# A change to a kernel

A Trainium2 kernel in raw Bass. Each change is traced through the code before it is run; then its result is given, and at the end why.

## The inputs

From the reference program:

~~~python
kernel_name = 'mk_prb_d1_jaxref_r4_4b6281'
~~~

The reference program's inputs, by name, type and shape:

~~~text
L0_attn_hidden_states: float32 [1, 2048, 512]
L0_attn_in_proj_w: float32 [2048, 512]
L0_attn_conv_w: float32 [1024, 4]
L0_attn_conv_b: float32 [1024]
L0_attn_x_proj_w: float32 [64, 1024]
L0_attn_dt_proj_w: float32 [1024, 32]
L0_attn_dt_proj_b: float32 [1024]
L0_attn_A: float32 [1024, 16]
L0_attn_D: float32 [1024]
L0_attn_out_proj_w: float32 [512, 1024]
L0_ffn_gate_w: float32 [64, 512]
L0_ffn_w_gate: float32 [64, 512, 352]
L0_ffn_w_up: float32 [64, 512, 352]
L0_ffn_w_down: float32 [64, 352, 512]
L0_ffn_sw_gate: float32 [512, 704]
L0_ffn_sw_up: float32 [512, 704]
L0_ffn_sw_down: float32 [704, 512]
~~~

## The kernel

This version passes the check below. Parts that the changes do not touch are left out, as marked.

~~~python
from contextlib import ExitStack
import concourse.bass as bass
from concourse import mybir
F32 = mybir.dt.float32
I32 = mybir.dt.int32
U32 = mybir.dt.uint32
F32R = mybir.dt.float32r
ALU = mybir.AluOpType
ACT = mybir.ActivationFunctionType
AX = mybir.AxisListType.X
P = 128
T, H = 2048, 512
KH = H // P
CH = 512
NCH = T // CH
TJ = CH // P
DI, NS, RANK, TAPS = 1024, 16, 32, 4
ND = DI // P
STEPS = NCH * ND
E, TOPK, CAP, I = 64, 6, 64, 352
NP = E // 2
# ... lines 22 to 25 left out
XS = H + E
ROWS = T + CAP
GS = 2
NG = NS // GS
EPS = 1e-5
HD = P // 2
NB = 4
DB = P // NB
# ... lines 34 to 42 stand in the diff
    with ExitStack() as ctx:
        def sb(name, shape, dt=F32):
            return ctx.enter_context(nc.sbuf_tensor(name, shape, dt))
        def ps(name, shape):
            return ctx.enter_context(nc.psum_tensor(name, shape, F32))
        def sem(name):
            return ctx.enter_context(nc.semaphore(name))
        ssm, ident, gidx, sidx = keep["ssm"], keep["ident"], keep["gidx"], keep["sidx"]
# ... lines 51 to 78 left out
        sioi = sb("slot_iota_i", [E, CAP], I32)
        sio = sb("slot_iota", [E, CAP])
        eq = tile_in.wu[:, :, :, :].rearrange("p a k i -> p (a k i)")[:, 0:TOPK * TJ * E].rearrange("p (k n) -> p k n", k=TOPK)
        chosen = sb("chosen", [P, TJ, E])
        val = sb("rank_if_chosen", [P, TJ, E])
        V = sb("rank_candidates", [E, CAP + CH])
        lst = sb("slot_rank", [E, CAP])
        lt1 = sb("slot_tmp1", [E, CAP])
# ... lines 87 to 92 stand in the diff
        sz = sb("silu_gate", [P, 2, CH])
        pT = ps("p_xT", [P, KH, CH])
        pL = ps("p_logits_ssm", [2 * E, CH])
        pIn = [ps(f"p_in{b}", [P, CH]) for b in range(2)]
        pS = ps("p_small", [P, CH])
# ... lines 98 to 104 stand in the diff
        s_xT, s_xnT = sem("xT_in_psum"), sem("xnT_ready")
        s_lps, s_lT, s_lg = sem("logitsT_in_psum"), sem("logitsT_ready"), sem("logits_in_psum")
        s_sh, s_ex, s_sc = sem("shift_ready"), sem("exp_ready"), sem("scores_ready")
# ... lines 108 to 114 left out
        s_z, s_zd = sem("zeros_set"), sem("zeros_stored")
        s_dve, s_halo = sem("vector_chain"), sem("halo_moved")
        s_lid, s_lps2, s_idx = sem("lists_ready"), sem("lists_in_psum"), sem("lists_stored")
# ... lines 118 to 128 left out
        def _(sp):
# ... lines 130 to 142 left out
            sp.wait_ge(s_z, 1)
# ... lines 144 to 151 stand in the diff
                    sp.dma_start(io["sz_d"][ND * c + d], sz[:, d % 2, :]).then_inc(s_szs[d % 2], 16)
            for c in range(NCH):
                sp.wait_ge(s_xnT, c + 1)
                sp.dma_start(io["xnT_d"][c], xnT[:, :, :]).then_inc(s_xTs, 16)
                sp.wait_ge(s_sc, c + 1)
# ... lines 157 to 168 left out
                sp.dma_start(io["xt_d"][0:STEPS].rearrange("(c d) p t -> c p d t", d=ND)[c], xt[:, :, :]).then_inc(s_xts, 16)
                sp.wait_ge(s_ssm, c + 1)
                for h in range(2):
                    own = slice(c * CH + h * CH // 2, c * CH + (h + 1) * CH // 2)
                    sp.dma_start(io["ts_d"][c][:, h * CH // 2:(h + 1) * CH // 2], ssm[E * h:E * h + RANK, :]).then_inc(s_bcs, 16)
                    sp.dma_start(io["bc_d"][:, own], ssm[E * h + RANK:E * h + E, :]).then_inc(s_bcs, 16)
# ... lines 175 to 187 left out
            for b in range(2):
                sp.wait_ge(s_szs[b], 16 * STEPS // 2)
            sp.wait_ge(s_zd, 16 * (1 + 2 * T // P))
# ... lines 191 to 195 left out
        def _(pool):
            pool.memset(zero[:, :], 0.0).then_inc(s_z, 1)
            pool.memset(ident[:, :], 0.0).then_inc(s_ident, 1)
            pool.memset(mhalf[:, :], -0.5).then_inc(s_const, 1)
            pool.wait_ge(s_ident, 1)
            pool.affine_select(out=ident[:, :], in_=ident[:, :], compare_op=ALU.not_equal, fill=1.0, base=0,
                               pattern=[[-1, P]], channel_multiplier=1).then_inc(s_ident, 1)
            pool.iota(eioi[:, :, :], [[0, TJ], [1, E]], base=0, channel_multiplier=0).then_inc(s_const, 1)
            pool.iota(tioi[:, :], [[-P, NCH * TJ]], base=T, channel_multiplier=-1).then_inc(s_const, 1)
            pool.iota(sioi[:, :], [[1, CAP]], base=0, channel_multiplier=0).then_inc(s_const, 1)
# ... lines 206 to 211 left out
            def w_lo(c, n):
                half, d = order[n]
# ... lines 214 to 225 left out
            pool.tensor_tensor(sel[:, :], ident[:, 0:P // 2], ident[:, P // 2:P], ALU.add).then_inc(keep["s_sel"], 1)
            pool.wait_ge(keep["s_sel"], 2)
            pool.tensor_tensor(sel4[:, :], sel[:, 0:DB], sel[:, DB:HD], ALU.add).then_inc(keep["s_sel"], 1)
# ... lines 229 to 238 left out
        def _(dve):
# ... lines 240 to 251 left out
            def ln_stats(c):
# ... lines 253 to 259 left out
                dve.tensor_scalar(vare[:, :], mv[:, :, 1], EPS, None, ALU.add).then_inc(s_var, 1)
# ... lines 261 to 276 left out
            def softmax_shift(c):
# ... lines 278 to 280 left out
                dve.tensor_tensor(sh[:, :, :], lg, mx[:, :].unsqueeze(2).to_broadcast([P, TJ, E]), ALU.subtract).then_inc(s_sh, 1)
            def scores(c):
# ... lines 283 to 287 left out
                dve.tensor_tensor(xs[:, :, H:XS], ex[:, :, :], rs[:, :].unsqueeze(2).to_broadcast([P, TJ, E]), ALU.mult).then_inc(s_sc, 1)
                dve.wait_ge(s_sc, c + 1)
# ... lines 290 to 296 left out
            def ranks(c):
# ... lines 298 to 305 left out
                dve.tensor_tensor(val[:, :, :], chosen[:, :, :],
                                  tio[:, c * TJ:c * TJ + TJ].unsqueeze(2).to_broadcast([P, TJ, E]), ALU.mult).then_inc(s_val, 1)
            def search(c, part):
# ... lines 309 to 316 left out
                if part == SEARCHES - 1 and c < NCH - 1:
                    settled()
                    dve.tensor_copy(V[:, 0:CAP], lst[:, :]).then_inc(s_list, 1)
# ... lines 320 to 324 left out
            for c in range(NCH):
                last = c == NCH - 1
# ... lines 327 to 350 left out
                if last:
# ... lines 352 to 354 left out
            chain(dve.tensor_tensor(lt1[:, :], lst[:, :], sio[:, :], ALU.add))
# ... lines 356 to 358 left out
            chain(dve.scalar_tensor_tensor(lidx[:, :], sio[:, :], float(T), lt2[:, :], ALU.add, ALU.subtract))
# ... lines 360 to 365 stand in the diff
            dve.tensor_copy(sidx[:, 1:], pL_scatter).then_inc(s_idx, 1)
            dve.tensor_copy(sidx[:, 0:1], pL_scatter[:, 0:1]).then_inc(s_idx, 1)
            dve.wait_ge(s_idx, 4)
        @block.scalar
        def _(act):
            act.wait_ge(s_w, 64)
            def w_hi(c, n):
# ... lines 373 to 375 left out
                half, d = order[n]
# ... lines 377 to 379 left out
                act.activation(wp[0][:, n % 2, :], win[:, tile, :], ACT.Copy).then_inc(s_whi, 1)
            def take_xT(c):
# ... lines 382 to 384 left out
                act.activation(xnT[:, :, :], pT[:, :, :], ACT.Copy).then_inc(s_xnT, 1)
                act.activation(xp[0][:, c % 2, :, :], pT[:, :, :], ACT.Copy).then_inc(s_xhi, 1)
# ... lines 387 to 395 left out
            def silu_gate(c, d):
# ... lines 397 to 400 left out
                act.activation(sz[:, d % 2, :], pIn[bank["gate", d]][:, :], ACT.Silu).then_inc(s_sz, 1)
            def take_V(c):
# ... lines 403 to 405 left out
                act.activation(V[:, CAP:], pV, ACT.Copy).then_inc(s_V, 1)
            def take_BT(c):
                act.wait_ge(s_btps, c + 1)
                act.activation(BT[:, c * BTC:c * BTC + BTC].rearrange("p (j n) -> p j n", j=JD),
                               pT[:, 0, 0:JD * E].rearrange("p (j e) -> p j e", j=JD)[:, :, RANK:RANK + NS], ACT.Copy).then_inc(s_bt, 1)
# ... lines 411 to 413 left out
            for c in range(NCH):
                act.wait_ge(s_conv, ND * c + ND)
                act.activation(xr[:, :, 0:TAPS - 1], xr[:, :, CH:CH + TAPS - 1], ACT.Copy).then_inc(s_halo, 1)
# ... lines 417 to 421 left out
                act.activation(lT[:, :], pL[:, 0:CH // 2], ACT.Copy).then_inc(s_lT, 1)
# ... lines 423 to 458 left out
                act.activation(ssm[:, :], pL[:, 0:CH // 2], ACT.Copy).then_inc(s_ssm, 1)
            take_BT(NCH - 1)
        @block.tensor
        def _(pe):
# ... lines 463 to 481 left out
            def in_proj(c, n):
                half, d = order[n]
# ... lines 484 to 491 left out
                ins.then_inc(s_in if half == "x" else s_zps, 1)
# ... lines 493 to 519 left out
            for c in range(NCH):
# ... lines 521 to 537 left out
                    turn_ranks(c)
# ... lines 539 to 547 stand in the diff
            return ctx.enter_context(nc.sbuf_tensor(name, shape, dt))
        def ps(name, shape):
            return ctx.enter_context(nc.psum_tensor(name, shape, F32))
        def sem(name):
            return ctx.enter_context(nc.semaphore(name))
        ident, sel, sel4, gidx, sidx = keep["ident"], keep["sel"], keep["sel4"], keep["gidx"], keep["sidx"]
        diag, Cb, A, Dp, dtb = keep["diag"], keep["C"], keep["A"], keep["D"], keep["dt_b"]
        tile_in, BT, load_C, load_xT = keep["tile_in"], keep["BT"], keep["load_C"], keep["load_xT"]
        wdt, ts, xa = tile_in.wdt, tile_in.ts, tile_in.xa
# ... lines 557 to 563 stand in the diff
        zl = sb("dt_ln", [P, CH])
        dts = sb("dt_rows", [P, CH])
        dtr = sb("dt_blocks", [P, 2, NB, CH])
        dtx = sb("dt_x", [P, CH])
        dtxT = sb("dt_x_T", [P, JD * P])
        dA = sb("dA", [P, NBUF, GS, CH])
        hb = sb("state", [P, NBUF, GS, CH])
        hc = [sb("h_times_C", [P, NB, GS, CH])[:, :, :, :], Cb[:, ND:, :].rearrange("p (b s) t -> p b s t", s=GS)]
        carry = sb("state_carry", [P, ND + STEPS, NS])
        xg = sb("tokens_of_pair", [P, XS])
        xgT = sb("tokens_T", [P, KH, P])
# ... lines 575 to 577 left out
        wsc = sb("score_of_slot", [P, STEPS + 2])
        gi = sb("gather_rows", [P, 2], I32)
# ... lines 580 to 582 left out
        pM = ps("p_dt", [P, CH])
        s_wd = sem("w_down_loaded")
# ... lines 585 to 593 stand in the diff
        s_se, s_hg = sem("sigmoid_parts"), sem("silu_g_ready")
        s_xTps, s_xT, s_gps, s_ups, s_sg, s_hh, s_hTps, s_hT, s_yps, s_yo = (
# ... lines 596 to 603 left out
        def _(sp):
            sp.sem_inc(s_gst, 32)
            sp.sem_inc(s_sz, 16)
            def load_wd(i):
# ... lines 608 to 618 stand in the diff
            load_wd(0)
            for i in range(STEPS):
                c, d = i // ND, i % ND
                sp.wait_ge(s_dtps, i + 2)
                if i + 2 < STEPS:
# ... lines 624 to 631 left out
                sp.wait_ge(s_hc, NG * ND * c + 5)
# ... lines 633 to 636 left out
                sp.wait_ge(s_dA, NG * i + 1)
                spread_dt(i + 1)
                sp.wait_ge(s_g, i + 1)
                sp.dma_start(sz[:, :], io["sz_d"][i]).then_inc(s_sz, 16)
                sp.dma_start(io["g_d"][i], gb[:, 1 - i % 2, :]).then_inc(s_gst, 16)
# ... lines 642 to 647 left out
                if i + 2 < STEPS:
# ... lines 649 to 651 left out
                sp.wait_ge(s_yps, i + 2)
# ... lines 653 to 690 stand in the diff
                    c = 2 * cc + cp
                    with pool.Fori(0, ND // 2) as j:
                        for u in range(2):
                            i = ND * c + (2 * j + u)
# ... lines 695 to 700 stand in the diff
                                                   Cb[:, NM * cp + GS * m:NM * cp + GS * m + GS, :], ALU.mult).then_inc(s_hc, 1)
                                if g == GATHER_AT:
                                    pool.wait_ge(s_xT, i + 1)
                                    gather(i + 1, 1 - u)
# ... lines 705 to 711 stand in the diff
            for t in (carry[:, :, :], hb[:, :, :, CH - 1], pY[:, :], pG[:, :]):
                dve.memset(t, 0.0).then_inc(s_c0, 1)
# ... lines 714 to 725 stand in the diff
                dve.wait_ge(s_sz, 16 * n + 16)
# ... lines 727 to 732 left out
            dve.sem_inc(s_hh, 1)
            with dve.Fori(0, NCH) as c:
                with dve.Fori(0, ND // 2) as j:
                    for u in range(2):
                        i = ND * c + (2 * j + u)
                        for g in range(NG):
                            dve.wait_ge(s_hc, NG * i + (g + 1))
                            dve.wait_ge(s_cry, NG * i + (g + 1))
                            dve.wait_ge(s_dA, NG * i + (g + 1))
                            dve.wait_ge(s_bps, NG * i + (g + 2))
                            for s in range(GS):
                                n = GS * g + s
                                ins = dve.tensor_tensor_scan(
                                    hb[:, g % NBUF, s, :], dA[:, g % NBUF, s, :],
                                    pB[:, g % 2, :].rearrange("p (t s) -> p s t", s=GS)[:, s, :],
                                    carry[:, bass.ds(i, 1), n:n + 1].rearrange("p a b -> p (a b)"), ALU.mult, ALU.add)
                            ins.then_inc(s_scan, 1)
# ... lines 750 to 756 stand in the diff
                                dve.wait_ge(s_hTps, i + 1)
                                dve.tensor_tensor(hh[:, :], sg[:, :], pG[:, 0:I], ALU.mult).then_inc(s_hg, 1)
                            if g == HH_AT + 1:
                                dve.wait_ge(s_ups, i + 2)
                                dve.wait_ge(s_hg, i + 1)
                                dve.tensor_tensor(hh[:, :], hh[:, :], pU[:, 0:I], ALU.mult).then_inc(s_hh, 1)
            gate(STEPS, 1)
        @block.scalar
        def _(act):
            act.preload_act_table_set("natural_log_exp_and_others")
            act.wait_ge(s_par, 48)
            def softplus_parts(n, d):
                act.wait_ge(s_dtps, n + 1)
                b = dtb[:, d:d + 1] if isinstance(d, int) else dtb[:, bass.ds(d, 1)]
                act.activation(zl[:, :], pM[:, :], ACT.Abs, bias=b).then_inc(s_za, 1)
                act.wait_ge(s_za, n + 1)
                act.sem_inc(s_past, 1)
                act.activation(pM[:, :], pM[:, :], ACT.Relu, bias=b).then_inc(s_zr, 1)
                act.activation(zl[:, :], zl[:, :], ACT.Exp, scale=-1.0).then_inc(s_ze, 1)
            def softplus_log(n):
# ... lines 777 to 790 stand in the diff
                act.wait_ge(s_dxTps, n + 1)
                if used is not None:
                    act.wait_ge(s_bps, used)
                own = slice(part * HD, part * HD + HD)
                act.activation(dtxT[:, :].rearrange("p (j d) -> p j d", j=JD)[:, :, own],
                               pM[:, :].rearrange("p (j d) -> p j d", j=JD)[:, :, own], ACT.Copy).then_inc(s_dxT[part], 1)
# ... lines 797 to 827 stand in the diff
                            ins.then_inc(s_dA, 1)
                            if g == 0:
                                act.wait_ge(s_sum, 2 * i + 1)
                                act.wait_ge(s_xa, 16 * i + 16)
                                x_times_D(u, Dp[:, bass.ds(d, 1)])
                            if g == 1:
                                take_dtxT(i, 1, NG * i + 1)
                            if g == WEIGHT_AT:
                                weight_outputs(i, u)
                                act.wait_ge(s_xTps, i + 1)
                                for a in range(2):
                                    r = slice(CAP * a, CAP * a + CAP)
                                    act.activation(wsc[r, bass.ds(i + 2, 1)], xg[r, bass.ds(i + (H + NP * a), 1)], ACT.Copy)
                                act.activation(xgT[:, :, :].rearrange("p k s -> p (k s)"), pU[:, :], ACT.Copy).then_inc(s_xT, 1)
# ... lines 842 to 847 stand in the diff
                            if g == SILU_AT + 1:
                                take_hT(i)
                                act.wait_ge(s_se, 2 * i + 1)
# ... lines 851 to 865 stand in the diff
                        steps(2 * cc + cp, cp, j)
            weight_outputs(STEPS, 0)
            take_hT(STEPS)
            weight_outputs(STEPS + 1, 1)
        @block.tensor
        def _(pe):
# ... lines 872 to 876 left out
            def dt_proj(n):
                pe.wait_ge(s_wdt, 32 * n + 32)
                pe.matmul(pM[:, :], wdt[:, :], ts[:, :], start=True, stop=True).then_inc(s_dtps, 1)
            def tokens_T(n):
                pe.wait_ge(s_xg, 16 * n + 16)
                xgk = xg[:, 0:H].rearrange("s (p k) -> s k p", k=KH)
                for k in range(KH):
                    ins = pe.transpose(pU[:, k * P:(k + 1) * P], xgk[:, k, :], ident[:, :])
# ... lines 885 to 890 stand in the diff
            def gate_or_up(pX, w, ks, s_done):
                for k in ks:
                    for a in range(2):
                        r = slice(CAP * a, CAP * a + CAP)
# ... lines 895 to 897 left out
            def transpose_h(n):
                pe.wait_ge(s_hh, n + 1)
# ... lines 900 to 910 left out
            def dBx(i, cp, g):
                pe.wait_ge(s_scan, NG * i + (g + 3))
# ... lines 913 to 915 left out
                for j in range(JD):
                    for half in range(2):
                        k = slice(HD * half, HD * half + HD)
                        for p in range(NB):
                            at = (p % 2 * NM + GS * m) * HD
# ... lines 921 to 924 left out
            def skip(i):
                pe.wait_ge(s_g, i + 1)
                pe.wait_ge(s_xD, i + 1)
                for b in range(NB):
                    own = slice(DB * b, DB * b + DB)
                    pe.matmul(pY[own, :], ident[:, own], xD[:, :], start=True, stop=False, skip_group_check=True)
            def sum_states(i, m, steps_ago):
                pe.wait_ge(s_hc, NG * i + (NB * m + 8 - NG * steps_ago))
                for s in range(GS):
                    for b in range(NB):
                        ins = pe.matmul(pY[DB * b:DB * b + DB, :], sel4[:, :], hc[m][:, b, s, :],
                                        start=False, stop=m == 1 and s == GS - 1, skip_group_check=True)
# ... lines 937 to 943 stand in the diff
                    c = 2 * cc + cp
                    with pe.Fori(0, ND) as d:
                        i = ND * c + d
# ... lines 947 to 952 stand in the diff
                        pe.wait_ge(s_xT, i + 1)
# ... lines 954 to 961 left out
                        pe.wait_ge(s_wu, 16 * i + 16)
# ... lines 963 to 978 stand in the diff
            down(STEPS)
def stage3(nc, io, keep):
    with ExitStack() as ctx:
        def sb(name, shape, dt=F32):
            return ctx.enter_context(nc.sbuf_tensor(name, shape, dt))
        def ps(name, shape):
            return ctx.enter_context(nc.psum_tensor(name, shape, F32))
        def sem(name):
            return ctx.enter_context(nc.semaphore(name))
# ... lines 988 to 1003 left out
        pO = [ps(f"p_out{b}", [P, H]) for b in range(TJ)]
# ... lines 1005 to 1010 left out
        s_past = sem("wait_passed3")
# ... lines 1012 to 1018 stand in the diff
        NK = ND + NI
        tiles = [(gc[:, d, :], wo[:, d, :], P) for d in range(ND)] + [(hs[0:n, m, :], swd[m][0:n, :], n) for m, n in enumerate(rows)]
        block = ctx.enter_context(nc.Block())
        @block.sync
        def _(sp):
            for c in range(1, NCH):
                keep["load_xT"](sp, c)
            for m, n in enumerate(rows):
# ... lines 1027 to 1034 stand in the diff
                sp.wait_ge(s_kused, NK * c + 2)
                sp.dma_start(gc[:, :, :], g_v[c]).then_inc(s_gc, 16)
# ... lines 1037 to 1039 left out
                sp.dma_start(xc[:, bass.ds(TJ * c, TJ), :], x_v[c]).then_inc(s_xc, 16)
                sp.dma_start(ma[:, :, :], ma_v[c]).then_inc(s_xc, 16)
                sp.dma_start(mb[:, :, :], mb_v[c]).then_inc(s_xc, 16)
# ... lines 1043 to 1048 left out
        def _(pool):
            pool.sem_inc(s_base, 1)
            def residuals(c):
                pool.wait_ge(s_xc, 48 * c + 48)
                pool.tensor_tensor(ma[:, :, :], ma[:, :, :], mb[:, :, :], ALU.add).then_inc(s_p1, 1)
                pool.wait_ge(s_p1, c + 1)
                own = slice(TJ * c, TJ * c + TJ) if isinstance(c, int) else bass.ds(TJ * c, TJ)
                pool.tensor_tensor(xc[:, own, :], xc[:, own, :], ma[:, :, :], ALU.add).then_inc(s_base, 1)
            with pool.Fori(0, NCH - 1) as c:
                residuals(c)
                pool.wait_ge(s_xhi, c + 2)
                pool.tensor_tensor(xlo[:, :, :], xT[:, bass.ds(KH * c + KH, KH), :], xhi[:, :, :], ALU.subtract).then_inc(s_xlo, 1)
            residuals(NCH - 1)
        @block.vector
        def _(dve):
# ... lines 1064 to 1067 left out
            def w_lo(tile, m):
                for a, w in enumerate((swg, swu)):
                    dve.wait_ge(s_whi, 2 * tile + (a + 1))
                    dve.tensor_tensor(wp[1][:, m % 2, a, :, 0:rows[m]], w[:, :, m * P:m * P + rows[m]],
                                      wp[0][:, m % 2, a, :, 0:rows[m]], ALU.subtract).then_inc(s_wlo, 1)
# ... lines 1073 to 1079 left out
            with dve.Fori(0, NCH) as c:
# ... lines 1081 to 1089 left out
                for j in range(TJ):
# ... lines 1091 to 1095 left out
                    dve.tensor_tensor(res[:, j % 2, :], xc[:, bass.ds(TJ * c + j, 1), :].rearrange("p a h -> p (a h)"), pO[j][:, :], ALU.add).then_inc(s_res, 1)
        @block.scalar
        def _(act):
            def x_hi(c):
                own = slice(0, KH) if isinstance(c, int) else bass.ds(KH * c, KH)
                if not isinstance(c, int):
                    act.wait_ge(keep["s_xT3"], 16 * NCH)
                act.activation(xhi[:, :, :], xT[:, own, :], ACT.Copy).then_inc(s_xhi, 1)
# ... lines 1104 to 1106 left out
            def w_hi(m):
                for a, w in enumerate((swg, swu)):
                    act.activation(wp[0][:, m % 2, a, :, 0:rows[m]], w[:, :, m * P:m * P + rows[m]], ACT.Copy).then_inc(s_whi, 1)
# ... lines 1110 to 1119 left out
            def k_hi(c, k):
# ... lines 1121 to 1124 left out
                    act.wait_ge(s_hs, NI * c + (k - ND + 3))
# ... lines 1126 to 1133 stand in the diff
                    k_hi(c, k)
# ... lines 1135 to 1167 left out
class TileInputs:
    def __init__(self, nc, io, ctx):
        sb = lambda name, shape: ctx.enter_context(nc.sbuf_tensor(name, shape, F32))
        self.io = io
# ... lines 1172 to 1180 left out
    def load_xa(self, sp, i):
        sp.dma_start(self.xa[:, i % 2, :], self.io["xt_d"][i]).then_inc(self.s_xa, 16)
# ... lines 1183 to 1189 left out
def layer_kernel(nc, io):
    with ExitStack() as ctx:
        sb = lambda name, shape, dt=F32: ctx.enter_context(nc.sbuf_tensor(name, shape, dt))
        sem = lambda name: ctx.enter_context(nc.semaphore(name))
        keep = {
            "ident": sb("identity", [P, P]),
            "sel": sb("half_identity", [P, HD]),
# ... lines 1197 to 1203 stand in the diff
            "D": sb("D_par", [P, 2 * ND]),
# ... lines 1205 to 1208 left out
            "s_diag": sem("diagonals_ready"),
# ... lines 1210 to 1217 stand in the diff
            m, own = a // 2, slice(c * CH, c * CH + CH)
            for p in (2 * (a % 2), 2 * (a % 2) + 1):
                row = NS + NM * p + m
                sp.dma_start(keep["C"][p * DB:p * DB + DB, NM * (c % 2) + m, :], io["bc_d"][row:row + 1, own].to_broadcast([DB, CH])).then_inc(keep["s_C"], 16)
        def load_xT(sp, c):
            sp.dma_start(keep["C"][:, KH * c:KH * c + KH, :], io["xnT_d"][c]).then_inc(keep["s_xT3"], 16)
        keep.update(load_C=load_C, load_xT=load_xT)
        with ExitStack() as first:
            keep["ssm"] = first.enter_context(nc.sbuf_tensor("x_proj_out", [2 * E, CH // 2], F32))
            stage1(nc, io, keep)
# ... lines 1228 to 1234 stand in the diff
def kernel(**inputs):
# ... lines 1236 to 1239 left out
    tiled = lambda a: np.ascontiguousarray(a.reshape(-1, P, a.shape[-1]).transpose(1, 0, 2))
    wi = v["in_proj_w"]
    wdt = np.ascontiguousarray(v["dt_proj_w"].T.reshape(RANK, ND, P).transpose(1, 0, 2))
    col = lambda a: np.ascontiguousarray(a.reshape(ND, P).T)
# ... lines 1244 to 1247 left out
    arrays = {
# ... lines 1249 to 1255 left out
        "A": v["A"].reshape(ND, NB, DB, NM // GS, GS, NB).transpose(5, 2, 0, 3, 1, 4).reshape(P, ND, NS),
        "D": np.concatenate([col(v["D"])] * 2, axis=1),
        "w_out": tiled(v["out_proj_w"].T),
        "w_router": tiled(v["gate_w"].T),
# ... lines 1260 to 1262 left out
    }
# ... lines 1264 to 1270 stand in the diff
    io["out"] = nc.dram_tensor("out", (T, H), F32, kind="ExternalOutput").ap()
    layer_kernel(nc, io)
    r = run_bass_kernel_spmd(nc, [{f"in_{k}": a for k, a in arrays.items()}], core_ids=[0])
    return r.results[0]["out"].reshape(1, T, H)
~~~

## The check

Each version is built for the chip and then run in the instruction-level simulator with its race detector on. The run must end, and the outputs must be finite and agree with the reference within bounds. A version can fail by a data race, a semaphore race, a deadlock, NaN or inf, wrong values, a read of memory that it has not written, or a refusal by the build. The simulator fills memory that was never written with NaN and refuses most reads of bytes that still belong to an earlier tile.

## Change 1, to the kernel above

~~~diff
--- before.py
+++ after.py
@@ -34,9 +34,9 @@
 NM = NS // NB
 JD = 4
 BTC = JD * NS
-GATHER_AT, SCATTER_AT = 0, 2
-DT_AT, HH_AT = 2, 4
-WEIGHT_AT, SOFTPLUS_AT, SILU_AT, DT_COPY_AT = 2, 3, 4, 6
+GATHER_AT, SCATTER_AT = 0, 4
+DT_AT, GATE_AT, HH_AT = 1, 3, 5
+WEIGHT_AT, SOFTPLUS_AT, SILU_AT, DT_COPY_AT, DIAG_AT = 2, 3, 4, 5, 6
 NBUF = 4
 assert NP == STEPS
 def stage1(nc, io, keep):
@@ -87,6 +87,7 @@
         lt2 = sb("slot_tmp2", [E, CAP])
         lidx = sb("slot_token", [E, CAP])
         lid2 = sb("slot_token_pairs", [NP, 2 * CAP])
+        lid2s = sb("slot_token_sums", [NP, 2 * CAP])
         xr = sb("conv_in", [P, ND, CH + TAPS - 1])
         xt = sb("conv_out", [P, ND, CH])
         zero = sb("zeros", [P, XS])
@@ -98,7 +99,7 @@
         lg = pS[:, 0:TJ * E].rearrange("p (j e) -> p j e", j=TJ)
         pV = pS[0:E, :]
         pL_gather = pIn[0][:, 0:NP]
-        pL_scatter = pIn[1][0:CAP, 0:E]
+        pL_scatter = pIn[1][:, 0:NP]
         s_x, s_w = sem("x_loaded"), sem("weights_loaded")
         s_const, s_ident = sem("constants_set"), sem("identity_set")
         s_var, s_rstd, s_xn = sem("var_ready"), sem("rstd_ready"), sem("xn_ready")
@@ -144,8 +145,8 @@
             sp.dma_start(io["xn_d"][T:ROWS, :], zero[0:CAP, :]).then_inc(s_zd, 16)
             def clear_sums(n):
                 rows = slice(n * P, (n + 1) * P)
-                sp.dma_start(io["moe_a"][rows, :], zero[:, 0:H]).then_inc(s_zd, 16)
-                sp.dma_start(io["moe_b"][rows, :], zero[:, 0:H]).then_inc(s_zd, 16)
+                for a in range(2):
+                    sp.dma_start(io["moe"][a * ROWS:(a + 1) * ROWS, :][rows, :], zero[:, 0:H]).then_inc(s_zd, 16)
             def store_gates(c, tiles):
                 for d in tiles:
                     sp.wait_ge(s_sz, ND * c + d + 1)
@@ -360,6 +361,8 @@
             settled()
             dve.tensor_copy(lid2[:, 0:CAP], lidx[0:NP, :]).then_inc(s_lid, 1)
             dve.tensor_copy(lid2[:, CAP:2 * CAP], lidx[NP:E, :]).then_inc(s_lid, 1)
+            dve.tensor_copy(lid2s[:, 0:CAP], lidx[0:NP, :]).then_inc(s_lid, 1)
+            dve.tensor_scalar(lid2s[:, CAP:2 * CAP], lidx[NP:E, :], float(ROWS), None, ALU.add).then_inc(s_lid, 1)
             dve.wait_ge(s_lps2, 1)
             dve.tensor_copy(gidx[:, 0:NP], pL_gather).then_inc(s_idx, 1)
             dve.tensor_copy(gidx[:, NP:], pL_gather[:, 0:1]).then_inc(s_idx, 1)
@@ -539,9 +542,9 @@
                 token_halves(c, wxp, xt, ND, s_xt, s_sps)
             turn_BC(NCH - 1)
             pe.wait_ge(s_sz, ND * NCH)
-            pe.wait_ge(s_lid, 2)
+            pe.wait_ge(s_lid, 4)
             pe.transpose(pL_gather, lid2[:, :], ident[0:NP, 0:NP])
-            pe.transpose(pL_scatter, lidx[:, :], ident[0:E, 0:E]).then_inc(s_lps2, 1)
+            pe.transpose(pL_scatter, lid2s[:, :], ident[0:NP, 0:NP]).then_inc(s_lps2, 1)
 def stage2(nc, io, keep):
     with ExitStack() as ctx:
         def sb(name, shape, dt=F32):
@@ -557,7 +560,7 @@
         s_par, s_xa, s_wdt, s_diag, s_C = keep["s_par"], tile_in.s_xa, tile_in.s_wdt, keep["s_diag"], keep["s_C"]
         wg, wu, s_wg, s_wu = tile_in.wg, tile_in.wu, tile_in.s_wg, tile_in.s_wu
         gb, yo, si = (keep[n] for n in ("gated", "expert_y", "scatter_rows"))
-        s_gst, s_sa, s_sb = keep["s_gst"], keep["s_sa"], keep["s_sb"]
+        s_gst, s_sc = keep["s_gst"], keep["s_sc"]
         wd = sb("w_down_pair", [P, 2, len(IK), H])
         sz = sb("silu_gate_tile", [P, CH])
         xD = sb("x_times_D", [P, CH])
@@ -585,9 +588,10 @@
         s_xg = sem("tokens_gathered")
         s_yz = sem("zero_rows_set")
         s_gi, s_si = sem("gather_rows_set"), sem("scatter_rows_set")
-        s_dtps, s_za, s_zr, s_ze, s_zl, s_dt, s_dtc, s_dtr = (
+        s_dtps, s_za, s_zr, s_ze, s_zl, s_dt, s_dtc = (
             sem("dt_in_psum"), sem("dt_abs_ready"), sem("dt_relu_ready"), sem("dt_exp_ready"), sem("dt_ln_ready"),
-            sem("dt_ready"), sem("dt_copied"), sem("dt_blocks_loaded"))
+            sem("dt_ready"), sem("dt_copied"))
+        s_dtr = [sem(f"dt_block{b}_loaded") for b in range(NB)]
         s_dtx, s_dxTps, s_dxT = sem("dtx_ready"), sem("dtxT_in_psum"), [sem(f"dtxT_ready{h}") for h in range(2)]
         s_bps, s_dA, s_scan, s_hc, s_sum, s_cry = (sem("dBx_in_psum"), sem("dA_ready"), sem("scan_done"), sem("hc_ready"),
                                                    sem("hc_summed"), sem("carry_saved"))
@@ -608,11 +612,10 @@
                 for m, (at, k) in enumerate(IK):
                     sp.dma_start(wd[0:k, :, m, :], io["w_down"][i][:, at:at + k, :].rearrange("a p h -> p a h")).then_inc(s_wd, 16)
             def spread_dt(n):
-                sp.wait_ge(s_dt, n + 1)
+                sp.wait_ge(s_dtc, n + 1)
                 for b in range(NB):
                     for p in range(NB):
-                        if p != b:
-                            sp.dma_start(dtr[DB * p:DB * p + DB, n % 2, b, :], dts[DB * b:DB * b + DB, :]).then_inc(s_dtr, 16)
+                        sp.dma_start(dtr[DB * p:DB * p + DB, n % 2, b, :], dts[DB * b:DB * b + DB, :]).then_inc(s_dtr[b], 16)
             sp.wait_ge(s_dtps, 1)
             tile_in.load_dt(sp, 1)
             spread_dt(0)
@@ -653,38 +656,35 @@
                 load_wd(i + 1)
             sp.wait_ge(s_g, STEPS + 1)
             sp.dma_start(io["g_d"][STEPS], gb[:, 1, :]).then_inc(s_gst, 16)
-            sp.wait_ge(s_dtr, 16 * NB * (NB - 1) * (STEPS + 1))
+            for b in range(NB):
+                sp.wait_ge(s_dtr[b], 16 * NB * (STEPS + 1))
         @block.gpsimd
         def _(pool):
             pool.memset(yo[:, :, :], 0.0).then_inc(s_yz, 1)
             for t in (hh[:, :], wsc[:, :], sz[:, :], hc[0], hc[1]):
                 pool.memset(t, 0.0).then_inc(s_c0, 1)
-            pool.iota(si[:, :, :], [[0, 2], [0, 2]], base=T, channel_multiplier=1).then_inc(s_si, 1)
+            pool.iota(si[:, :], [[0, 2]], base=T, channel_multiplier=1).then_inc(s_si, 1)
             pool.wait_ge(s_yz, 1)
-            for half in range(2):
-                own = slice(half * CAP // 2, (half + 1) * CAP // 2)
-                pool.dma_start(io["moe_a"][T:ROWS, :][own, :], yo[own, 0, :]).then_inc(s_sa, 16)
-                pool.dma_start(io["moe_b"][T:ROWS, :][own, :], yo[own, 0, :]).then_inc(s_sb, 16)
+            for a in range(2):
+                pool.dma_start(io["moe"][a * ROWS + T:(a + 1) * ROWS, :], yo[0:CAP, 0, :]).then_inc(s_sc, 16)
+            def gather_rows(n, u):
+                pool.tensor_copy(gi[:, u:u + 1], gidx[:, n:n + 1] if isinstance(n, int) else gidx[:, bass.ds(n, 1)]).then_inc(s_gi, 1)
             def gather(n, u):
-                pool.tensor_copy(gi[:, u:u + 1], gidx[:, n:n + 1] if isinstance(n, int) else gidx[:, bass.ds(n, 1)]).then_inc(s_gi, 1)
                 pool.wait_ge(s_gi, n + 1)
                 pool.sem_inc(s_past, 1)
                 pool.indirect_dma_start(xg[:, :], None, io["xn_d"],
                                         bass.IndirectOffsetOnAxis(ap=gi[:, u:u + 1].bitcast(U32), axis=0)).then_inc(s_xg, 16)
-            def scatter(n, u, last=False):
+            def scatter_rows(n, u):
+                pool.wait_ge(s_sc, 16 * n + 16)
+                pool.tensor_copy(si[:, u:u + 1], sidx[:, n - 1:n] if isinstance(n, int) else sidx[:, bass.ds(n - 1, 1)]).then_inc(s_si, 1)
+            def scatter(n, u):
                 pool.wait_ge(s_yo, n + 1)
-                pool.wait_ge(s_sa, 16 * n + 32)
-                pool.wait_ge(s_sb, 16 * n + 32)
-                if not last:
-                    for a in range(2):
-                        at = n + NP * a
-                        col = sidx[:, at:at + 1] if isinstance(n, int) else sidx[:, bass.ds(at, 1)]
-                        pool.tensor_copy(si[:, 1 - u, a:a + 1], col).then_inc(s_si, 1)
-                pool.wait_ge(s_si, 2 * n + (1 if last else 3))
+                pool.wait_ge(s_sc, 16 * n + 32)
+                pool.wait_ge(s_si, n + 1)
                 pool.sem_inc(s_past, 1)
-                for a, (acc, s_s) in enumerate(((io["moe_a"], s_sa), (io["moe_b"], s_sb))):
-                    pool.indirect_dma_start(acc, bass.IndirectOffsetOnAxis(ap=si[:, u, a:a + 1].bitcast(U32), axis=0),
-                                            yo[CAP * a:CAP * a + CAP, u, :], None, compute_op=ALU.add).then_inc(s_s, 16)
+                pool.indirect_dma_start(io["moe"], bass.IndirectOffsetOnAxis(ap=si[:, u:u + 1].bitcast(U32), axis=0),
+                                        yo[:, u, :], None, compute_op=ALU.add).then_inc(s_sc, 16)
+            gather_rows(0, 0)
             gather(0, 0)
             with pool.Fori(0, NCH // 2) as cc:
                 for cp in range(2):
@@ -695,6 +695,10 @@
                             pool.wait_ge(s_C, 32 * ND * c + 32 * ND)
                             for g in range(NG):
                                 m, b, q = g // NB, g % NB, g % NBUF
+                                if g == GATHER_AT:
+                                    gather_rows(i + 1, 1 - u)
+                                if g == SCATTER_AT:
+                                    scatter_rows(i + 1, 1 - u)
                                 pool.wait_ge(s_sum, 2 * i + (m + 1))
                                 pool.wait_ge(s_scan, NG * i + (g + 5))
                                 pool.tensor_tensor(hc[m][:, b, :, :], hb[:, q, :, :],
@@ -705,7 +709,8 @@
                                 if g == SCATTER_AT:
                                     scatter(i, u)
             scatter(STEPS, 0)
-            scatter(STEPS + 1, 1, last=True)
+            scatter_rows(STEPS + 1, 1)
+            scatter(STEPS + 1, 1)
         @block.vector
         def _(dve):
             dve.sem_inc(s_scan, 4)
@@ -714,12 +719,12 @@
             dve.wait_ge(s_par, 48)
             def next_dt(n):
                 dve.wait_ge(s_zl, n + 1)
-                dve.tensor_tensor(dts[:, :], pM[:, :], zl[:, :], ALU.add).then_inc(s_dt, 1)
+                dve.tensor_tensor(pM[:, :], pM[:, :], zl[:, :], ALU.add).then_inc(s_dt, 1)
             def next_dtx(n, u):
                 dve.wait_ge(s_xa, 32 if isinstance(n, int) else 16 * n + 16)
                 dve.wait_ge(s_dt, n + 1)
                 by_row = "p (i j r) -> p i j r"
-                dve.tensor_tensor(dtx[:, :].rearrange("p (j i r) -> p i j r", i=2, j=JD), dts[:, :].rearrange(by_row, i=2, j=JD),
+                dve.tensor_tensor(dtx[:, :].rearrange("p (j i r) -> p i j r", i=2, j=JD), pM[:, :].rearrange(by_row, i=2, j=JD),
                                   xa[:, u, :].rearrange(by_row, i=2, j=JD), ALU.mult).then_inc(s_dtx, 1)
             def gate(n, u):
                 dve.wait_ge(s_gst, 16 * n + 16)
@@ -750,7 +755,7 @@
                             if g == DT_AT:
                                 next_dt(i + 1)
                                 next_dtx(i + 1, 1 - u)
-                            if g == DT_AT + 1:
+                            if g == GATE_AT:
                                 gate(i, 1 - u)
                             if g == HH_AT:
                                 dve.wait_ge(s_sg, i + 1)
@@ -777,14 +782,12 @@
                 act.wait_ge(s_zr, n + 1)
                 act.wait_ge(s_ze, n + 1)
                 act.activation(zl[:, :], zl[:, :], ACT.Ln, bias=1.0).then_inc(s_zl, 1)
-            def dt_blocks(n, u, used):
-                act.wait_ge(s_dt, n + 1)
+            def take_dt(n, used):
+                act.wait_ge(s_dtx, n + 1)
                 if used is not None:
-                    act.wait_ge(s_dA, used)
-                for b in range(NB):
-                    own = slice(DB * b, DB * b + DB)
-                    ins = act.activation(dtr[own, u, b, :], dts[own, :], ACT.Copy)
-                ins.then_inc(s_dtc, 1)
+                    for b in range(NB):
+                        act.wait_ge(s_dtr[b], used)
+                act.activation(dts[:, :], pM[:, :], ACT.Copy).then_inc(s_dtc, 1)
             def x_times_D(u, d):
                 act.activation(xD[:, :], xa[:, u, :], ACT.Copy, scale=d).then_inc(s_xD, 1)
             def take_dtxT(n, part, used):
@@ -797,31 +800,29 @@
             def weight_outputs(n, u):
                 col = wsc[:, n:n + 1] if isinstance(n, int) else wsc[:, bass.ds(n, 1)]
                 act.wait_ge(s_yps, n + 1)
-                act.wait_ge(s_sa, 16 * n + 16)
-                act.wait_ge(s_sb, 16 * n + 16)
+                act.wait_ge(s_sc, 16 * n + 16)
                 act.activation(yo[:, u, :], pG[:, :], ACT.Copy, scale=col).then_inc(s_yo, 1)
             def take_hT(n):
                 act.wait_ge(s_hTps, n + 1)
                 act.activation(hT[:, :, :].rearrange("p m s -> p (m s)"), pU[:, 0:len(IK) * P], ACT.Copy).then_inc(s_hT, 1)
             softplus_parts(0, 0)
             softplus_log(0)
+            take_dt(0, None)
             take_dtxT(0, 0, None)
-            dt_blocks(0, 0, None)
             act.wait_ge(s_c0, CLEARED)
-            act.wait_ge(s_sa, 32)
-            act.wait_ge(s_sb, 32)
+            act.wait_ge(s_sc, 32)
             def steps(c, cp, j):
                     for u in range(2):
                         i = ND * c + (2 * j + u)
                         d = 2 * j + u
-                        act.wait_ge(s_dtc, i + 1)
-                        act.wait_ge(s_dtr, 16 * NB * (NB - 1) * i + 16 * NB * (NB - 1))
                         for g in range(NG):
                             q, b = g % NBUF, g % NB
                             row, at = (i + (ND - 1), g + NG - NBUF) if g < NBUF else (i + ND, g - NBUF)
                             act.wait_ge(s_scan, NG * i + (g + 1))
                             act.activation(carry[:, bass.ds(row, 1), GS * at:GS * at + GS].rearrange("p a b -> p (a b)"),
                                            hb[:, q, :, CH - 1], ACT.Copy).then_inc(s_cry, 1)
+                            if g < NB:
+                                act.wait_ge(s_dtr[g], 16 * NB * i + 16 * NB)
                             for s in range(GS):
                                 ins = act.activation(dA[:, q, s, :], dtr[:, u, b, :], ACT.Exp,
                                                      scale=A[:, bass.ds(d, 1), GS * g + s:GS * g + s + 1].rearrange("p a b -> p (a b)"))
@@ -842,6 +843,8 @@
                             if g == SOFTPLUS_AT:
                                 softplus_parts(i + 1, d + 1)
                                 softplus_log(i + 1)
+                            if g == DT_COPY_AT:
+                                take_dt(i + 1, 16 * NB * i + 16 * NB)
                             if g == SILU_AT:
                                 act.wait_ge(s_gps, i + 2)
                                 act.activation(sg[:, :], pG[:, 0:I], ACT.Exp, scale=-1.0).then_inc(s_se, 1)
@@ -851,15 +854,14 @@
                                 act.activation(sg[:, :], sg[:, :], ACT.Ln, bias=1.0).then_inc(s_se, 1)
                                 act.wait_ge(s_se, 2 * i + 2)
                                 act.activation(sg[:, :], sg[:, :], ACT.Exp, scale=-1.0).then_inc(s_sg, 1)
-                            if g == DT_COPY_AT:
-                                dt_blocks(i + 1, 1 - u, NG * i + 1)
-                            if g == NG - 1:
-                                take_dtxT(i + 1, 0, NG * i + 7)
+                            if g == DIAG_AT:
                                 for a in range(ND):
                                     ins = act.activation(
                                         diag[:, bass.ds(d + ND * (1 - cp), 1), a * HD:a * HD + HD].rearrange("p x r -> p (x r)"), sel[:, :],
                                         ACT.Copy, scale=BT[:, bass.ds(BTC * c + (BTC + ND * d + a), 1)])
                                 ins.then_inc(s_diag, 1)
+                            if g == NG - 1:
+                                take_dtxT(i + 1, 0, NG * i + 7)
             with act.Fori(0, NCH // 2) as cc:
                 for cp in range(2):
                     with act.Fori(0, ND // 2) as j:
@@ -885,6 +887,7 @@
                 ins.then_inc(s_xTps, 1)
             def dtx_T(n):
                 pe.wait_ge(s_dtx, n + 1)
+                pe.wait_ge(s_dtc, n + 1)
                 for j in range(JD):
                     ins = pe.transpose(pM[:, j * P:(j + 1) * P], dtx[:, j * P:(j + 1) * P], ident[:, :])
                 ins.then_inc(s_dxTps, 1)
@@ -937,7 +940,6 @@
                 ins.then_inc(s_sum, 1)
             dt_proj(0)
             dtx_T(0)
-            tokens_T(0)
             pe.wait_ge(s_c0, CLEARED)
             with pe.Fori(0, NCH // 2) as cc:
                 for cp in range(2):
@@ -947,6 +949,8 @@
                         pe.wait_ge(s_diag, ND * c + ND)
                         pe.wait_ge(s_dxT[0], i + 1)
                         dBx(i, cp, 0)
+                        pe.wait_ge(s_hh, i + 1)
+                        tokens_T(i)
                         pe.wait_ge(s_dxT[1], i + 1)
                         dt_proj(i + 1)
                         dBx(i, cp, 1)
@@ -963,16 +967,14 @@
                         gate_or_up(pU, wu, range(KH // 2), s_ups)
                         dBx(i, cp, 4)
                         gate_or_up(pU, wu, range(KH // 2, KH), s_ups)
+                        dtx_T(i + 1)
                         dBx(i, cp, 5)
-                        dtx_T(i + 1)
+                        skip(i)
                         dBx(i, cp, 6)
-                        skip(i)
                         sum_states(i, 0, 0)
                         dBx(i, cp, 7)
                         pe.wait_ge(s_hg, i + 1)
                         down(i)
-                        pe.wait_ge(s_hh, i + 2)
-                        tokens_T(i + 1)
             sum_states(STEPS, 1, 1)
             transpose_h(STEPS)
             pe.wait_ge(s_yo, STEPS + 1)
@@ -1012,7 +1014,7 @@
         s_p1, s_base, s_res, s_st = sem("residual_part"), sem("residual_ready"), sem("out_ready"), [sem(f"out_stored{b}") for b in range(2)]
         tok = "(c j p) h -> c p j h"
         x_v = io["x"].rearrange(tok, p=P, j=TJ)
-        ma_v, mb_v = (io[m][0:T, :].rearrange(tok, p=P, j=TJ) for m in ("moe_a", "moe_b"))
+        ma_v, mb_v = (io["moe"][a * ROWS:a * ROWS + T, :].rearrange(tok, p=P, j=TJ) for a in range(2))
         out_v = io["out"].rearrange("(c j p) h -> c j p h", p=P, j=TJ)
         g_v = io["g_d"][1:STEPS + 1].rearrange("(c d) p t -> c p d t", d=ND)
         rows = [min(P, ISH - m * P) for m in range(NI)]
@@ -1027,8 +1029,7 @@
                 sp.dma_start(swd[m][0:n, :], io["sw_down"][m * P:m * P + n, :]).then_inc(s_w, 16)
             sp.dma_start(wo[:, :, :], io["w_out"]).then_inc(s_w, 16)
             sp.wait_ge(keep["s_gst"], 16 * (STEPS + 3))
-            sp.wait_ge(keep["s_sa"], 16 * (STEPS + 4))
-            sp.wait_ge(keep["s_sb"], 16 * (STEPS + 4))
+            sp.wait_ge(keep["s_sc"], 16 * (STEPS + 4))
             for b in range(2):
                 sp.sem_inc(s_st[b], 16)
             with sp.Fori(0, NCH) as c:
@@ -1126,8 +1127,7 @@
                 for a, src in enumerate(tiles[k][:2]):
                     act.activation(kp[0][0:tiles[k][2], k % 2, a, :], src, ACT.Copy).then_inc(s_khi, 1)
             act.wait_ge(s_w, 16 * (NI + 1))
-            act.wait_ge(keep["s_sa"], 16 * (STEPS + 4))
-            act.wait_ge(keep["s_sb"], 16 * (STEPS + 4))
+            act.wait_ge(keep["s_sc"], 16 * (STEPS + 4))
             with act.Fori(0, NCH - 1) as c:
                 silus(c)
                 for k in range(2, NK):
@@ -1197,7 +1197,7 @@
             "sel4": sb("sum_over_states", [P, DB]),
             "BT": sb("B_by_token", [P, (NCH + 1) * BTC]),
             "gidx": sb("gather_lists", [P, NP + 1], I32),
-            "sidx": sb("scatter_lists", [CAP, E + 1], I32),
+            "sidx": sb("scatter_lists", [P, NP + 1], I32),
             "diag": sb("B_diagonals", [P, 2 * ND, CH]),
             "C": sb("C_bcast", [P, 2 * ND, CH]),
             "A": sb("A_par", [P, ND, NS]),
@@ -1210,8 +1210,7 @@
             "s_C": sem("C_loaded"),
             "s_xT3": sem("xnT_loaded"),
             "s_gst": sem("gated_stored"),
-            "s_sa": sem("scattered_a"),
-            "s_sb": sem("scattered_b"),
+            "s_sc": sem("scattered"),
             "s_w3": sem("shared_gate_up_loaded"),
         }
         def load_C(sp, c, a):
@@ -1228,7 +1227,7 @@
         keep.update({
             "gated": sb("y_gated", [P, 2, CH]),
             "expert_y": sb("expert_y", [P, 2, H]),
-            "scatter_rows": sb("scatter_rows", [CAP, 2, 2], I32),
+            "scatter_rows": sb("scatter_rows", [P, 2], I32),
         })
         stage2(nc, io, keep)
         stage3(nc, io, keep)
@@ -1264,7 +1263,7 @@
     arrays = {k: np.ascontiguousarray(a) for k, a in arrays.items()}
     nc = bacc.Bacc("TRN2", target_bir_lowering=False, num_devices=1)
     io = {k: nc.dram_tensor(f"in_{k}", a.shape, F32, kind="ExternalInput").ap() for k, a in arrays.items()}
-    for name, shape in (("xn_d", (ROWS, XS)), ("moe_a", (ROWS, H)), ("moe_b", (ROWS, H)), ("xt_d", (STEPS, P, CH)), ("sz_d", (STEPS, P, CH)),
+    for name, shape in (("xn_d", (ROWS, XS)), ("moe", (2 * ROWS, H)), ("xt_d", (STEPS, P, CH)), ("sz_d", (STEPS, P, CH)),
                         ("g_d", (STEPS + 1, P, CH)), ("bc_d", (2 * NS, T)), ("ts_d", (NCH, RANK, CH)),
                         ("xnT_d", (NCH, P, KH, CH))):
         io[name] = nc.dram_tensor(name, shape, F32, kind="Internal").ap()
~~~

### Trace

1. The hunks in order.
   - Slot constants: SCATTER_AT 4, DT_AT 1, GATE_AT 3, HH_AT 5, DT_COPY_AT 5, DIAG_AT 6.
   - Stage 1: `lid2s` [32,128]; `pL_scatter` becomes [128,32] in pIn[1]; `moe` is cleared in two halves; two more `s_lid` increments; the transpose input changes.
   - Stage 2 names: `s_sc` replaces `s_sa`/`s_sb`; `s_dtr` becomes four semaphores.
   - SP: `spread_dt` waits `s_dtc` and makes 16 copies.
   - Pool: `si` is [P,2], index copies are separate functions, one indirect scatter covers both experts.
   - DVE: dt stays in pM; gate and hh slots are named.
   - ACT: `take_dt` copies pM to `dts`; per-block `s_dtr` waits; diagonals move to g=6.
   - PE: `dtx_T` also waits `s_dtc` and moves before dBx 5; skip moves before dBx 6; `tokens_T(i)` moves after dBx 0.
   - Stage 3, `keep` and DRAM: `s_sc` waits, `sidx` [P,33], `moe` of 2*ROWS rows.

2. Scatter lists. `lid2s` row p holds expert p's tokens in columns 0:64 and expert p+32's tokens plus ROWS in 64:128. The transpose gives slot by pair, [128,32], and `sidx[:, 1:]` is 32 wide. Both fit. PE waits `s_lid` 4, matching four increments. ROWS = 2112, so the largest row is 2112+2048+63 = 4223, within 4224 and exact in fp32. The new `tensor_scalar` has one SBUF tensor input and an immediate, so the two-input quadrant rule does not touch it.

3. Are destination rows unique in one scatter? The Trainium skill's page on DMA says a repeated index loses an addend. Within an expert, tokens differ and empty slots use T+slot; the second expert lies a whole ROWS higher. The initial iota gives 2048..2175; 2112..2175 are real rows of the second half, but yo is pG=0 times wsc=0, so zeros are added. Unique and harmless.

4. Does each scatter use the right pair? `sidx[k]` is pair k-1 with column 0 duplicated. The old code set scatter n+1 from column n; now `scatter_rows(n)` takes n-1. Same pair, n-2. For n=1 the data are zeros from the cleared score column; for n=33 column 32 is pair 31.

5. `s_sc`. Two initial DMAs give 32; scatter(n) ends at 48+16n. scatter(n) waits 16n+32, the full total before it, so only one is in flight. `scatter_rows(i+1)` waits 16i+32, scatter(i-1) complete, then overwrites its `si` column. `weight_outputs(n)` waits 16n+16, scatter(n-2) complete, before `yo[:, u]`. Stage 3 waits 16*36 = 576; supplied 32+16*34 = 576. The `moe` rows T.. of each half are set by the initial DMAs and rows below T by `clear_sums`; `s_zd` still totals 16*(1+32).

6. `s_si`. iota gives 1; in step i the copy for i+1 precedes scatter(i), which waits i+1. Could the copy for i+1 satisfy that wait instead of the copy for i? Each Pool core works the instructions in order on its own partitions, and completion joins all cores, so the count i+1 covers iota and copies 1..i. The GPSIMD page's warning concerns reads across cores; these copies stay in their partition, and the DMA waits on the semaphore. Tail: before scatter(32) the count is 33; after `scatter_rows(33)` it is 34, and scatter(33) waits 34.

7. `gi`. `gather_rows(i+1, 1-u)` no longer follows `wait_ge(s_xT, i+1)`. Could gather(i-1) still read that column? Step i-1 passed `wait_ge(s_xT, i)` before gather(i), and that count needs `tokens_T(i-1)`, which waited `s_xg` 16i. gather(i-1) has ended. gather(i+1) waits `s_gi` i+2, and the copies have supplied exactly i+2.

8. pM life in step i. ACT g=1 reads it in `take_dtxT(i,1)`; PE waits `s_dxT[1]` i+1 and runs `dt_proj(i+1)`; ACT g=3 applies Abs, Relu, Exp, Ln; DVE after scan 1 adds in place on `s_zl` i+2, then multiplies on `s_dt` i+2; ACT g=5 copies to `dts` on `s_dtx` i+2; PE `dtx_T(i+1)` waits `s_dtx` and the new `s_dtc` i+2. No two engines share the bank unordered. Each DVE op has one PSUM input and fp32 data. The next Abs write to `zl` follows `take_dt`, hence the DVE read.

9. `dts` and `dtr`. `take_dt(i+1)` waits each `s_dtr[b]` at 64i+64, spread(i) complete: four DMAs per block. The next spread cannot start until `s_dtc` i+2, so no later DMA can fill these counts. Writing `dtr` slot (i+1)%2 waits `s_dA` 8i+1, after every dA of step i-1. ACT waits its block for g=0..3; g=4..7 reuse those. The final wait is 64*33, with 33 spreads. At the start ACT runs `take_dt(0)` before `take_dtxT(0,0)`, while PE `dtx_T(0)` needs `s_dtc` 1: no cycle.

10. Could DVE at g=1 wait for ACT g=3 for ever? `s_scan` starts at 4, so ACT g=3 needs 8i+4, already true after step i-1. ACT g=2 needs `s_yps` i+1, `s_sc` 16i+16 and `s_xTps` i+1. PE supplies the last after dBx 0, on `s_hh` i+1 (DVE step i-1) and gather(i) (Pool step i-1). `dt_proj(i+1)` then needs ACT g=1 and the `s_wdt` load of tile i+1. No link needs a later scan of step i. ACT g=5 needs 8i+6, scan 1, which precedes `next_dt`.

11. PE at `dtx_T(i+1)` waits for ACT g=5. That ACT slot needs scan 1 and gate matmuls printed or implied before the up matmuls; `take_dt` precedes `take_hT` and needs no late PE work. skip(i) needs DVE gate at g=3, requiring dBx 3 and the earlier half-1 sum; the gate stays at slot 3. DVE g=5 needs `s_sg` from ACT g=5 and g=6 needs `s_ups`, both without dBx 6 or 7. PE reaches `down(i)` after `s_hg`. Lines 954-961, with part of this order, are left out.

12. SP now waits on `s_dtc`, which adds a dependence on `xa(i+1)`. If SP loaded `xa(i+1)` after that spread, it would hang. `next_dtx(0)` waits `s_xa` 32, so two tiles precede step 0, and the step i load would be i+2, matching `if i + 2 < STEPS`. The load lines are left out; the printed counts favour a load one iteration earlier.

13. Does moving `tokens_T` expose pU? Its last reader is the hh product, covered by the same `s_hh` count; `take_hT(i-1)` preceded the up matmuls. xg is not replaced until `s_xT`, after ACT's score reads and xgT copy. The diagonals at g=6 write the other chunk's half, whose dBx reads ended a chunk earlier. `take_dtxT(i+1,0)` keeps its `s_bps` guard.

14. Space: `lid2s` adds 512 B per partition in stage 1, `sidx` gives back 128. The total cannot be formed. Two extra semaphores net are small against the 256 on the core, of which some are reserved.

15. No printed line yields a fault. The riskiest new access is PE's transpose into pM while ACT copies dt out, closed by `pe.wait_ge(s_dtc, n + 1)`. The remaining doubts are the unprinted SP order (a hang), the `s_si` wait with a later copy pending, and stage 1 space. The forecast is a pass.

Verdict before the run: it passes the check (chance of passing: 77 in 100).

### Result

The version passed the check. It also gave the right result on a Trainium2 chip.

## Why change 1 passed

A near version failed with a data race:

~~~text
RaceCondition: Single-core race (core 0)
WRITE(scatter_rows) without proper synchronization with prior op READ(scatter_rows) that updates scattered to 48, but this WRITE only waited on scattered >= 32.
Prior Instruction I-3933 :  PL DMACopy out=[dt.float32@moe_set:[[512, 4224], [1, 512]]] in=[dt.float32@expert_y_set:[[1024, 128], [1, 512]], dt.uint32@scatter_rows_set:[[2, 128], [1, 1]], R[Pool_last_index_3931]] queue=qPoolDynamic mode=Copy oob_is_err=True cce_op=AluOpType.add single_packet=False ant_dge_precooked=False  update:S[scattered]+=16
[cut]
~~~

From that version to this one:

~~~diff
--- before.py
+++ after.py
@@ -676,4 +676,5 @@
                                         bass.IndirectOffsetOnAxis(ap=gi[:, u:u + 1].bitcast(U32), axis=0)).then_inc(s_xg, 16)
             def scatter_rows(n, u):
+                pool.wait_ge(s_sc, 16 * n + 16)
                 pool.tensor_copy(si[:, u:u + 1], sidx[:, n - 1:n] if isinstance(n, int) else sidx[:, bass.ds(n - 1, 1)]).then_inc(s_si, 1)
             def scatter(n, u):
~~~

The easiest break is the Pool overwriting a column of `si` while an indirect DMA still reads its row numbers. `scatter(n, u)` reads `si[:, u:u + 1]`, and `scatter_rows(n + 2, u)` rewrites that column. Two initial DMAs leave `s_sc` at 32; `scatter(0, 0)` raises it to 48. In step 1, `scatter_rows(2, 0)` runs before `scatter(1, 1)`, so without its own wait the last `s_sc` wait passed is that of `scatter(0, 0)`, 32.

The near version's message gives these numbers: the prior DMA updates `scattered` to 48, the write waited only for 32. It names the buffer and the DMA; that the pair is `scatter(0, 0)` and the copy of `scatter_rows(2, 0)` is inferred. The added `pool.wait_ge(s_sc, 16 * n + 16)` gives 48 at n = 2, and in general the completion of `scatter(n - 2)`. The old kernel had the copy behind the `s_sa` and `s_sb` waits inside `scatter`; splitting it off removed that cover.

The deciding rule is in the message and on the Trainium skill's page on DMA: issue order does not complete a transfer, its full semaphore count does. The changed `dts`/`pM` exchange holds too: `take_dt` waits for the old copies, and `dtx_T` waits on `s_dtc`.

The trace in hindsight. The forecast was right. Step 5 decided it: "`scatter_rows(i+1)` waits 16i+32, scatter(i-1) complete, then overwrites its `si` column". Recounted, scatter(i-1) ends at 32+16i, so the wait is exact. Step 15 ranked the `pM` transpose as the riskiest access; the near version shows that the `si` copy is at least as delicate, and step 5 had closed it.

Step 12 rested on left-out `xa` load lines, and step 11 partly on left-out PE lines. The pass settles the doubts about the SP order, the `s_si` count and stage 1 space for the check, and the separate chip run gave the right result.

To carry over. When a copy into a double-buffered index column is moved ahead of the DMA call that used to wait first, check that a wait passed before the copy, on the full completion count itself or through a chain of waits as in step 7, covers the DMA that last read that column.
